# A change to a kernel

A Trainium2 kernel in raw Bass for eight cores. Each change is traced through the code before it is run; then its result is given, and at the end why.

## The inputs

From the reference program:

~~~python
kernel_name = 'mk_seq_postln_d1_jaxref_r4_085bc8'
~~~

The reference program's inputs, by name, type and shape, before any split over the cores:

~~~text
L0_attn_x: float32 [8, 1024, 256]
L0_attn_ln_gamma: float32 [256]
L0_attn_ln_beta: float32 [256]
L0_attn_Wq: float32 [256, 256]
L0_attn_bq: float32 [256]
L0_attn_Wk: float32 [256, 256]
L0_attn_bk: float32 [256]
L0_attn_Wv: float32 [256, 256]
L0_attn_bv: float32 [256]
L0_attn_Wo: float32 [256, 256]
L0_attn_bo: float32 [256]
L0_ffn_W_r: float32 [256, 256]
L0_ffn_W_k: float32 [256, 256]
L0_ffn_W_v: float32 [256, 256]
L0_ffn_mu_r: float32 [256]
L0_ffn_mu_k: float32 [256]
~~~

## The kernel

This version passes the check below. Parts that the changes do not touch are left out, as marked.

~~~python
from contextlib import ExitStack
import concourse.bass as bass
from concourse import mybir
F32 = mybir.dt.float32
F16 = mybir.dt.float16
I32 = mybir.dt.int32
ALU = mybir.AluOpType
ACT = mybir.ActivationFunctionType
AX = mybir.AxisListType
NCORES = 8
P = 128
L, D = 1024, 256
H, DH = 16, 16
HG = 4
NG = H // HG
NT = L // P
CH = 512
CT = CH // P
HALVES = L // CH
KC = D // P
PAIR = DH // 2
ROWS = PAIR * H
FEED = ((0, 2), (2, 4), (4, 6), (6, 7), (7, 8))
FEED_PLACE = ((0, 0), (1, 0), (0, 0), (1, 0), (1, 1))
BEFORE = {2: 0, 3: 1, 4: 1}
NE = len(FEED)
ET = max(t1 - t0 for t0, t1 in FEED)
ST = ET * P
EPS = 1e-5
QPART = (0, 0, 1)
KPART = (0, 1, 0)
SLOTS = len(QPART)
STACK = SLOTS * DH
SHIFT = 2
HALF = P // 2
PAIRS = H // 2
GP = HG // 2
MSCALE = 2.0 ** -14
MASKED, SELECT = -65504.0, 32768.0
TINY = 1e-30
EXPONENT_MASK = 0x7F800000
VW = 32
RING = 4
VECTORS = ("gamma", "beta", "bq", "bk", "bv", "mu_r", "mu_k")
GAMMA, BETA, BQ, BK, BV, MU_R, MU_K = range(len(VECTORS))
S1_BANKS, S2_BANKS, ACC, DENSE = (0, 1, 2, 7), (3, 4, 5), 6, 7
N1, N2 = len(S1_BANKS), len(S2_BANKS)
STAGES = [(t0, t1, g) for t0, t1 in ((0, CT), (CT, CT + ET), (CT + ET, NT)) for g in range(NG)]
NS = len(STAGES)
HALF_STAGES = sum(t0 < CT for t0, t1, g in STAGES)
WARM = 56
EARLY_BANKS = (S1_BANKS[2], ACC, DENSE, S2_BANKS[2], ACC, DENSE, S2_BANKS[2], DENSE)
START = 28.0
EARLY = 3
HUNGRY, STARVED, PATIENCE = 2.0, 0.8, 3.0
FIRST, LAST = ("split", "klow", "qlow"), ("x2",)
ORDER = {"S": ("T", "12!", "11!", "22!", "1!", "2!", "12", "D!", "P", "D"),
         "P": ("T", "12!", "11!", "22!", "1!", "2!", "P", "D!", "12", "D"),
         "D": ("T", "12!", "11!", "22!", "1!", "2!", "P", "D!", "12", "D")}
def packed(w):
    return [(0, 2), (1, 3)] if w <= CH // 2 else [(0,), (1,), (2,), (3,)]
def first_pass_items(t0, t1):
    out = []
    for t in range(t0, t1):
        for half in range(t // CT + 1):
            w = CH if half < t // CT else (t % CT + 1) * P
            out += [(t, half, heads, w, half == t // CT) for heads in packed(w)]
    return out
def second_pass_units(t0, t1):
    before, diagonal = list(range(t0)), list(range(t0, t1))
    order = before[:1]
    for j in range(max(t0, t1 - t0)):
        order += diagonal[j:j + 1] + before[1 + j:2 + j]
    return [(j, max(0, j - t0) * P, j >= t0) for j in order]
ITEMS = [first_pass_items(t0, t1) for t0, t1, g in STAGES]
UNITS = [(n, *u) for n, (t0, t1, g) in enumerate(STAGES) for u in second_pass_units(t0, t1)]
WIDTH = [(STAGES[n][1] - STAGES[n][0]) * P - o for n, j, o, _ in UNITS]
FIRST_UNIT = [min(U for U, u in enumerate(UNITS) if u[0] == n) for n in range(NS)]
LAST_UNIT = [max(U for U, u in enumerate(UNITS) if u[0] == n) for n in range(NS)]
DIAGONAL = [U for U, u in enumerate(UNITS) if u[3]]
ENTRIES = [(U, heads) for U in range(len(UNITS)) for heads in packed(WIDTH[U])]
PIECES = [(U, k) for U in range(len(UNITS)) for k in range(2 if WIDTH[U] > CH // 2 else 1)]
LAST_PIECE = [max(i for i, p in enumerate(PIECES) if p[0] == U) for U in range(len(UNITS))]
READY = [max(n for n, (t0, t1, g) in enumerate(STAGES) if t0 < FEED[e][1] <= t1) for e in range(NE)]
READ_BY = {"oturn": "onorm", "aturn": "atT", "oproj": "y", "yturn": "y1T", "kproj": "relu", "rproj": "gate",
           "kv": "ff"}
def attention_order():
# ... lines 88 to 93 left out
    cut, probs_read, acc_free = {}, [], START
# ... lines 95 to 98 left out
    def feed_forward(e):
        tiles = FEED[e][1] - FEED[e][0]
        wide = {"PE": 0.88, "ACT": 0.21, "DVE": 0.27, "POOL": 0.52}
        us = {k: v * tiles for k, v in wide.items()}
        early = e < EARLY
        return [
            (("aturn", e), "PE", 0.22 * tiles), (("atT", e), "ACT", us["ACT"] + 0.1), (("oproj", e), "PE", us["PE"]),
            (("y", e), "DVE", us["DVE"] + 0.1), (("moments1", e), "DVE", 0.5 * tiles), (("rdev1", e), "POOL", 1.4),
            (("ln1", e), *(("ACT", 0.6 * tiles) if early else ("DVE", 0.4 * tiles))),
            (("yturn", e), "PE", 0.22 * tiles), (("y1T", e), "ACT", us["ACT"] + 0.1),
            (("dx", e), *(("POOL", us["POOL"]) if early else ("DVE", us["DVE"] + 0.1))),
            (("xk", e), "DVE", 0.38 * tiles), (("kproj", e), "PE", us["PE"]), (("xr", e), "DVE", 0.38 * tiles),
            (("relu", e), "ACT", us["ACT"] + 0.1), (("square", e), "ACT", us["ACT"] + 0.1), (("rproj", e), "PE", us["PE"]),
            (("gate", e), "ACT", us["ACT"] + 0.1), (("kv", e), "PE", us["PE"]), (("ff", e), "DVE", us["DVE"] + 0.1),
            (("z", e), *(("POOL", us["POOL"]) if early else ("DVE", us["DVE"] + 0.1))),
            (("moments2", e), "DVE", 0.5 * tiles), (("rdev2", e), "POOL", 1.4),
            (("ln2", e), *(("ACT", 0.6 * tiles) if early else ("DVE", 0.4 * tiles))), (("out", e), "SP", 0.5)]
    def stage_maximum(n):
        return [(("highest", n), "DVE", 0.2)] * (STAGES[n][0] >= CT) + [
            (("split", n), "POOL", 0.9), (("mturn", n), "PE", 0.1), (("mrow", n), "DVE", 0.2),
            (("mwrite", n), "SP", 0.4), (("mload", n), "SP", 1.2)]
    landing = {"mwrite": 1.4, "mload": 2.4, "write": 2.2, "stack": 2.8}
    chains = [[START + 30 + 8 * e, [(("x2", e), "POOL", 1.0 * (FEED[e][1] - FEED[e][0]))]] for e in range(NE)]
# ... lines 122 to 126 left out
    def in_turn(step):
        return (step[0], step[1] - 1 if len(step) == 2 else None) not in ahead
    def done(step, start, end, chain):
        kind = step[0]
        for dense, reader in READ_BY.items():
# ... lines 132 to 149 left out
    for _ in range(200000):
# ... lines 151 to 185 left out
        U = ENTRIES[entries[entry]][0] if entry < len(ENTRIES) else 0
# ... lines 187 to 213 left out
        mode = kind_mode
        def stream(row, us):
            nonlocal at
            begin = max([at] + (array if row is None else [array[row]]))
            for r in (0, 1) if row is None else (row,):
                array[r] = begin + us
            at = begin + 0.004
            return begin + us
# ... lines 222 to 275 left out
STEPS, PARTNER = attention_order()
def slots(kinds, number):
    which = [s for s in STEPS if s[0] in kinds]
    return {s: (k % number, k // number) for k, s in enumerate(which)}
S1_SLOT = slots(("max", "mturn", *READ_BY), N1)
S2_SLOT = slots(("weights",), N2)
FIRST_MAX = {n: next(s for s in STEPS if s[0] == "max" and s[1] == n) for n in range(NS)}
FIRST_WEIGHTS = next(s for s in STEPS if s[0] == "weights")
def banks_read(which):
    return {slot: 1 + max(use for s, use in which if s == slot) for slot, _ in which}.items()
def stage_read(n):
    return banks_read([S1_SLOT["max", n, i] for i in range(len(ITEMS[n]))])
def weights_made(U):
    return banks_read([S2_SLOT["weights", i] for i, (V, _) in enumerate(ENTRIES) if V == U])
SECOND_PASS = min(i for i, s in enumerate(STEPS) if s[0] in ("weights", "pv", *READ_BY))
def program(nc, x, vectors, wq, wk, wv, bo, wo, wr, wkk, wvv, cos, sin, out):
    ctx = ExitStack()
    with ctx:
        scope = [ctx]
        def sb(name, shape, dt=F32):
            return scope[-1].enter_context(nc.sbuf_tensor(name, shape, dt))
        def dram(name, shape, dt):
            return nc.dram_tensor(name, shape, dt, kind="Internal").ap()
        def sem(name):
            return ctx.enter_context(nc.semaphore(name))
        banks = [ctx.enter_context(nc.psum_tensor(f"bank{i}", [P, CH], F32)) for i in range(8)]
# ... lines 302 to 336 left out
        y1T = sb("y1T", [P, KC, L + 1])
        NORM0, NORM1, NORM2 = 0, HALVES, HALVES + NE
        stats = sb("stats", [P, HALVES + 2 * NE, CT, 6])
        mv = sb("mv", [P, HALVES + 2 * NE, CT, 2])
        vare = sb("vare", [P, HALVES + 2 * NE, CT])
        rdev = sb("rdev", [P, HALVES + 2 * NE, CT])
# ... lines 343 to 363 left out
        y1 = sb("y1", [P, 2, ET, D])
        dx = sb("dx", [P, 2, KC, ST])
        xr = sb("xr", [P, 2, KC, ST])
        xk = sb("xk", [P, 2, KC, ST])
        r_sb = sb("r_sb", [P, 2, ET, D])
        ka = sb("ka", [P, 2, KC, ST])
        z = sb("z", [P, 2, ET, D])
        zo = sb("zo", [P, 2, ET, D])
# ... lines 372 to 379 left out
        s_out = [sem(f"out_written{e}") for e in range(NE)]
        WRITTEN = 16 * 2 * 2 * 2
        STACKED = 16 * 2 * 2
        MLOADED = 16 * 2
# ... lines 384 to 389 left out
        s_stats, s_mv0, s_mv1, s_mv2 = sem("stats"), sem("mean_var0"), sem("mean_var1"), sem("mean_var2")
        s_vare, s_rdev0, s_rdev1, s_rdev2 = sem("var_eps"), sem("rdev0"), sem("rdev1"), sem("rdev2")
# ... lines 392 to 403 left out
        s2_filled = [sem(f"second_scores{s}") for s in range(N2)]
        s2_read = [sem(f"weights_made{s}") for s in range(N2)]
        s_highest, s_mhighpart, s_split = sem("highest"), sem("max_high_part"), sem("max_split")
        s_awake = sem("kept_awake")
        s_cut, s_pv = sem("diagonal_cut"), sem("values_summed")
        s_osum, s_orec, s_onorm = sem("sums_out"), sem("sums_reciprocal"), sem("attention_normalised")
        s_y1, s_dx, s_xk, s_xr = sem("y1"), sem("dx"), sem("xk"), sem("xr")
        s_ka, s_z, s_zo = sem("ka"), sem("z"), sem("zo")
        def filled(step):
            slot, use = S1_SLOT[step]
            return s1_filled[slot], use + 1
        def read(step):
            slot, use = S1_SLOT[step]
            return s1_read[slot], use + 1
        def bank_of(step):
            return banks[S1_BANKS[S1_SLOT[step][0]]]
        def rows(step):
            return bank_of(step)[:, 0:width(step[1]) * KC].rearrange("p (t d) -> p t d", d=D)
        def turned_rows(step):
            return bank_of(step)[:, 0:width(step[1]) * KC].rearrange("p (k t) -> p k t", k=KC)
        def projected(n, c):
            return banks[(S1_BANKS if n == "k" else S2_BANKS)[c]]
        def tokens(u):
            return slice(u * CH, (u + 1) * CH)
        def step_tokens(e, shift=0):
            return slice(FEED[e][0] * P + shift, FEED[e][1] * P + shift)
        def step_tiles(e):
            return slice(*FEED[e])
        def tiles_of(e):
            return FEED[e][1] - FEED[e][0]
        def width(e):
            return tiles_of(e) * P
        def tiled(buffer, e):
            b, t = FEED_PLACE[e]
            return buffer[:, b, t:t + tiles_of(e)]
        def turned(buffer, e):
            b, t = FEED_PLACE[e]
            return buffer[:, b, :, t * P:t * P + width(e)]
        with nc.Block() as block:
            @block.sync
            def _(sp):
                def load_weight(n):
                    sp.dma_start(w_sb[n][:, :, :], weight[n].rearrange("(k p) n -> p k n", p=P)).then_inc(s_w[n], 16)
                def load_x(i, t0, t1):
                    sp.dma_start(x_sb[:, t0:t1, :], x[t0 * P:t1 * P].rearrange("(t p) d -> p t d", p=P)).then_inc(s_x[i], 16)
                def load_tables(u):
                    sp.dma_start(cos_sb[:, tokens(u)], cos[:, tokens(u)]).then_inc(s_table[u], 16)
                    sp.dma_start(sin_sb[:, tokens(u)], sin[:, tokens(u)]).then_inc(s_table[u], 16)
                def write_part(n, u, part):
                    made = (s_high, s_low)[part][n]
                    kept, which = (q_dram, QPART) if n == "q" else (k_dram, KPART)
                    held = [s for s in range(SLOTS) if which[s] == part]
                    step = held[1] - held[0] if len(held) > 1 else 1
                    for c in range(2):
                        sp.wait_ge(made, 2 * u + c + 1)
                        sp.dma_start(kept[u, held[0]:held[-1] + 1:step, c].rearrange("s p t -> p s t"),
                                     parts[n][:, u, part, c].unsqueeze(1).to_broadcast([P, len(held), CH]))\
                          .then_inc(s_written[u], 16)
                def load_stacks(u, g):
                    pairs = slice(g * GP, (g + 1) * GP)
                    sp.wait_ge(s_written[u], WRITTEN)
                    for odd in range(2):
                        rows_of = slice(odd * HALF, odd * HALF + STACK)
                        for stack, kept in ((k_st, k_dram), (q_st, q_dram)):
                            sp.dma_start(stack[rows_of, pairs, tokens(u)],
                                         kept[u].rearrange("s c (r h o) t -> o (s c r) h t", h=PAIRS, o=2)[odd, :, pairs, :])\
                              .then_inc(s_stack[u][g], 16)
                load_x(0, 0, 2)
                load_x(1, 2, CT)
                sp.dma_start(col[:, :, :].rearrange("p n k -> p (n k)"), vectors).then_inc(s_vectors, 16)
                load_weight("k")
                load_weight("q")
                load_x(2, CT, NT)
                load_tables(0)
                load_weight("o")
                sp.dma_start(bo_row[:, :], bo).then_inc(s_bo, 16)
                load_weight("v")
                load_tables(1)
                sp.wait_ge(s_mask, 2)
                sp.dma_start(mask[HALF:P], mask[0:HALF]).then_inc(s_maskcopy, 16)
                sp.wait_ge(s_onesrow, 1)
                for odd in range(2):
                    sp.dma_start(k_st[odd * HALF + STACK:odd * HALF + STACK + SHIFT].rearrange("s h (u t) -> s (h u) t", t=CH),
# ... lines 487 to 493 left out
                for step in STEPS:
# ... lines 495 to 499 left out
                    elif kind == "mwrite":
# ... lines 501 to 503 left out
                        slot, use = S1_SLOT["mturn", n]
                        sp.wait_ge(s1_read[slot], use + 1)
                        sp.dma_start(m_dram[n, 0:number], mturn[0:number, n % 2, :]).then_inc(s_mwrite[n], 16)
                    elif kind == "mload":
                        n = step[1]
                        t0, t1, g = STAGES[n]
                        sp.wait_ge(s_mwrite[n], 16)
                        for odd in range(2):
                            sp.dma_start(q_st[odd * HALF + STACK:odd * HALF + STACK + SHIFT, g * GP:(g + 1) * GP, t0 * P:t1 * P],
                                         m_dram[n, 0:SHIFT * HG * (t1 - t0)]
                                         .rearrange("(s h o t) n -> o s h (t n)", s=SHIFT, h=GP, o=2)[odd])\
                              .then_inc(s_mload[n], 16)
                    elif kind == "out":
                        e = step[1]
                        sp.wait_ge(s_zo, e + 1)
                        sp.dma_start(out[step_tokens(e)].rearrange("(t p) d -> p t d", p=P), tiled(zo, e))\
                          .then_inc(s_out[e], 16)
                for e in range(NE):
                    sp.wait_ge(s_out[e], 16)
            @block.gpsimd
            def _(pool):
                constant = [0]
                def link(ins):
                    constant[0] += 1
                    ins.then_inc(s_const, 1)
                    pool.wait_ge(s_const, constant[0])
                variances = [0]
                def reciprocal_deviation(norm, i, tiles, moments, done):
                    n = norm + i
                    pool.wait_ge(moments, i + 1)
                    variances[0] += 1
                    pool.tensor_scalar(vare[:, n, 0:tiles], mv[:, n, 0:tiles, 1], EPS, 1.0, ALU.add, ALU.mult)\
                        .then_inc(s_vare, 1)
                    pool.wait_ge(s_vare, variances[0])
                    pool.tensor_tensor(rdev[:, n, 0:tiles], vare[:, n, 0:tiles], exponent[:, 0:tiles], ALU.pow)\
                        .then_inc(done, 1)
                shifts = [0]
                def normal_shift(norm, i, tiles, rdev_done):
                    n = norm + i
                    shifts[0] += 2
                    pool.wait_ge(rdev_done, i + 1)
                    pool.tensor_tensor(shift[:, n, 0:tiles], mv[:, n, 0:tiles, 0], rdev[:, n, 0:tiles], ALU.mult)\
                        .then_inc(s_shift, 1)
                    pool.wait_ge(s_shift, shifts[0] - 1)
                    pool.tensor_scalar(shift[:, n, 0:tiles], shift[:, n, 0:tiles], -1.0, 1.0, ALU.mult, ALU.mult)\
                        .then_inc(s_shift, 1)
                def late_low(n, c):
                    pool.wait_ge(s_high[n], 2 + c + 1)
                    pool.tensor_tensor(parts[n][:, 1, 1, c], rot[n][:, c, :], parts[n][:, 1, 0, c], ALU.subtract)\
                        .then_inc(s_low[n], 1)
                pool.memset(exponent[:, :], -0.5).then_inc(s_exponent, 1)
                link(pool.memset(ident[:, :], 0.0))
                pool.affine_select(out=ident[:, :], in_=ident[:, :], compare_op=ALU.not_equal, fill=1.0,
# ... lines 557 to 592 left out
                link(pool.tensor_copy(ident16[:, :], ident[:, :]))
                pool.memset(y1T[:, :, 0:1], 0.0).then_inc(s_zero, 1)
                pool.wait_ge(s_w["vv"], 16)
                pool.tensor_scalar(w_sb["vv"][:, :, :], w_sb["vv"][:, :, :], 0.5, 1.0, ALU.mult, ALU.mult).then_inc(s_halved, 1)
                for step in STEPS:
                    kind = step[0]
                    if kind == "cut":
                        U = step[1]
                        for slot, number in weights_made(U):
                            pool.wait_ge(s2_read[slot], number)
                        tile = probs[:, U % RING, :, 0:P]
                        pool.affine_select(out=tile, in_=tile, compare_op=ALU.is_ge, fill=0.0, base=0,
                                           pattern=[[0, HG], [1, P]], channel_multiplier=-1).then_inc(s_cut, 1)
                    elif kind == "rdev1":
                        reciprocal_deviation(NORM1, step[1], tiles_of(step[1]), s_mv1, s_rdev1)
                        if step[1] < EARLY:
                            normal_shift(NORM1, step[1], tiles_of(step[1]), s_rdev1)
                    elif kind == "rdev2":
                        reciprocal_deviation(NORM2, step[1], tiles_of(step[1]), s_mv2, s_rdev2)
                        if step[1] < EARLY:
                            normal_shift(NORM2, step[1], tiles_of(step[1]), s_rdev2)
                    elif kind in ("klow", "qlow"):
                        late_low(kind[0], step[1])
                    elif kind == "split":
                        n = step[1]
                        t0, t1, g = STAGES[n]
                        m = HG * (t1 - t0)
# ... lines 620 to 628 left out
                        highest = mhigh[:, n % 2, 0:m] if t0 >= CT else mx[:, n % 2, 0, 0:m]
                        pool.tensor_scalar(mnegative[:, 0:m], highest, -MSCALE, 1.0, ALU.mult, ALU.mult).then_inc(s_negative, 1)
                        pool.wait_ge(s_negative, n + 1)
                        pool.tensor_copy(mparts[:, 0:m], mnegative[:, 0:m]).then_inc(s_mhighpart, 1)
                        pool.wait_ge(s_mhighpart, n + 1)
                        pool.tensor_tensor(mparts[:, m:2 * m], mnegative[:, 0:m], mparts[:, 0:m], ALU.subtract)\
                            .then_inc(s_split, 1)
                    elif kind == "z" and step[1] < EARLY:
                        e = step[1]
                        pool.wait_ge(*read(("kv", e)))
                        pool.tensor_tensor(tiled(z, e), tiled(z, e), tiled(y1, e), ALU.add).then_inc(s_z, 1)
                    elif kind == "x2":
                        e = step[1]
                        tokens_e = x_sb[:, step_tiles(e), :]
                        pool.wait_ge(s_xn, HALVES)
                        pool.wait_ge(s_biasout, 1)
                        pool.tensor_tensor(tokens_e, tokens_e, tokens_e, ALU.add).then_inc(s_doubled, 1)
                        pool.wait_ge(s_doubled, e + 1)
                        pool.tensor_tensor(tokens_e, tokens_e, bias[:, :].unsqueeze(1).to_broadcast([P, tiles_of(e), D]),
                                           ALU.add).then_inc(s_x2, 1)
                    elif kind == "dx" and step[1] < EARLY:
                        e = step[1]
                        pool.wait_ge(*read(("yturn", e)))
                        pool.wait_ge(s_zero, 1)
                        if e in BEFORE:
                            pool.wait_ge(s_xr, BEFORE[e] + 1)
                        pool.tensor_tensor(turned(dx, e), y1T[:, :, step_tokens(e, 1)], y1T[:, :, step_tokens(e)],
                                           ALU.subtract).then_inc(s_dx, 1)
            @block.vector
            def _(dve):
                counted = [0]
                def moments(norm, i, src, tiles, done):
                    n = norm + i
                    for t in range(tiles):
                        ins = dve.bn_stats(stats[:, n, t, :], src[:, t, :])
                    counted[0] += 1
                    ins.then_inc(s_stats, 1)
                    dve.wait_ge(s_stats, counted[0])
                    for t in range(tiles):
                        ins = dve.bn_aggr(mv[:, n, t, :], stats[:, n, t, :])
                    ins.then_inc(done, 1)
                def normalise(norm, i, src, dst, tiles, moments_done, rdev_done, done):
                    n = norm + i
                    dve.wait_ge(moments_done, i + 1)
                    dve.wait_ge(rdev_done, i + 1)
                    for t in range(tiles):
                        ins = dve.tensor_scalar(dst[:, t, :], src[:, t, :], mv[:, n, t, 0:1], rdev[:, n, t:t + 1],
                                                ALU.subtract, ALU.mult)
                    ins.then_inc(done, 1)
                def products(n, u, c):
                    bank = projected(n, c)
                    b = col[:, BQ if n == "q" else BK, c:c + 1]
                    dve.wait_ge(s_proj[n], 2 * u + c + 1)
                    for table, dst in ((late_cos[n] if u else cos_sb[:, tokens(u)], mulc),
                                       (late_sin[n] if u else sin_sb[:, tokens(u)], muls)):
                        ins = dve.scalar_tensor_tensor(out=dst[:, c, :], in0=bank[:, :], scalar=b, in1=table[:, :],
                                                       op0=ALU.add, op1=ALU.mult)
                    ins.then_inc(s_mul[n], 1)
                def rotate(n, u):
                    dve.wait_ge(s_mul[n], 2 * u + 2)
                    dve.tensor_tensor(rot[n][:, 0, :], mulc[:, 0, :], muls[:, 1, :], ALU.subtract).then_inc(s_rot[n], 1)
                    dve.tensor_tensor(rot[n][:, 1, :], muls[:, 0, :], mulc[:, 1, :], ALU.add).then_inc(s_rot[n], 1)
                def low_part(n):
                    sigma = scale[:, 0:1] if n == "q" else scale[:, 1:2]
                    for c in range(2):
                        dve.wait_ge(s_rot[n], c + 1)
                        dve.wait_ge(s_high[n], c + 1)
                        dve.scalar_tensor_tensor(out=parts[n][:, 0, 1, c], in0=rot[n][:, c, :], scalar=sigma,
                                                 in1=parts[n][:, 0, 0, c], op0=ALU.mult, op1=ALU.subtract)\
                           .then_inc(s_low[n], 1)
                def sum_bounds():
                    dve.wait_ge(s_boundsum, 1)
                    dve.tensor_reduce(bound[:, :], banks[S2_BANKS[2]][:, 0:2 * (2 * KC + 1)].rearrange("p (n j) -> p n j", n=2),
                                      AX.X, ALU.add).then_inc(s_bound, 1)
                def finish_scales():
                    dve.wait_ge(s_root, 1)
                    dve.scalar_tensor_tensor(out=ratio[:, :], in0=root[:, 0:1], scalar=DH ** -0.25, in1=root[:, 1:2],
                                             op0=ALU.mult, op1=ALU.mult).then_inc(s_scalestep, 1)
                    dve.wait_ge(s_scalestep, 1)
                    dve.tensor_scalar(scale[:, 0:1].bitcast(I32), ratio[:, :].bitcast(I32), EXPONENT_MASK, None,
                                      ALU.bitwise_and).then_inc(s_scalestep, 1)
                    dve.wait_ge(s_scalestep, 2)
                    dve.reciprocal(ratio[:, :], scale[:, 0:1]).then_inc(s_scalestep, 1)
                    dve.wait_ge(s_scalestep, 3)
                    dve.tensor_scalar(scale[:, 1:2], ratio[:, :], DH ** -0.5, 1.0, ALU.mult, ALU.mult).then_inc(s_scale, 1)
                dve.wait_ge(s_x[0], 16)
                dve.wait_ge(s_x[1], 16)
# ... lines 716 to 745 left out
                for step in STEPS:
# ... lines 747 to 780 left out
                    elif kind == "onorm":
                        n = step[1]
                        t0, t1, g = STAGES[n]
                        tiles = t1 - t0
                        dve.wait_ge(*filled(("oturn", n)))
                        by_query = bank_of(("oturn", n))[:, 0:tiles * P].rearrange("p (t h w) -> p t h w", h=HG, w=VW)
                        reciprocal = orec[:, n, 0:tiles * HG].rearrange("p (t h) -> p t h", h=HG)
# ... lines 788 to 792 left out
                           .then_inc(s1_read[S1_SLOT["oturn", n][0]], 1)
                    elif kind == "y":
                        e = step[1]
                        dve.wait_ge(*filled(("oproj", e)))
                        dve.wait_ge(s_x2, e + 1)
                        if e in BEFORE:
                            dve.wait_ge(s_y1, BEFORE[e] + 1)
                        dve.tensor_tensor(tiled(y, e), x_sb[:, step_tiles(e), :], rows(("oproj", e)), ALU.add)\
                           .then_inc(s1_read[S1_SLOT["oproj", e][0]], 1)
                    elif kind == "moments1":
                        e = step[1]
                        dve.wait_ge(*read(("oproj", e)))
                        moments(NORM1, e, tiled(y, e), tiles_of(e), s_mv1)
                    elif kind == "ln1" and step[1] >= EARLY:
                        e = step[1]
                        if e in BEFORE:
                            dve.wait_ge(s_z, BEFORE[e] + 1)
                            dve.wait_ge(*filled(("yturn", BEFORE[e])))
                        normalise(NORM1, e, tiled(y, e), tiled(y1, e), tiles_of(e), s_mv1, s_rdev1, s_y1)
                    elif kind == "dx" and step[1] >= EARLY:
                        e = step[1]
                        dve.wait_ge(*read(("yturn", e)))
                        dve.wait_ge(s_xr, BEFORE[e] + 1)
                        dve.tensor_tensor(turned(dx, e), y1T[:, :, step_tokens(e, 1)],
                                          y1T[:, :, step_tokens(e)], ALU.subtract).then_inc(s_dx, 1)
                    elif kind in ("xk", "xr"):
                        e = step[1]
                        dst, mu, used, made = (xk, MU_K, "kproj", s_xk) if kind == "xk" else (xr, MU_R, "rproj", s_xr)
                        dve.wait_ge(s_dx, e + 1)
                        if e in BEFORE:
                            dve.wait_ge(*filled((used, BEFORE[e])))
                        for k in range(KC):
                            ins = dve.scalar_tensor_tensor(out=turned(dst, e)[:, k, :], in0=turned(dx, e)[:, k, :],
                                                           scalar=col[:, mu, k:k + 1], in1=y1T[:, k, step_tokens(e)],
                                                           op0=ALU.mult, op1=ALU.add)
                        ins.then_inc(made, 1)
                    elif kind == "ff":
                        e = step[1]
                        dve.wait_ge(*filled(("kv", e)))
                        dve.wait_ge(*read(("rproj", e)))
                        if e in BEFORE:
                            dve.wait_ge(s_zo, BEFORE[e] + 1)
                        dve.scalar_tensor_tensor(out=tiled(z, e), in0=tiled(r_sb, e), scalar=1.0,
                                                 in1=rows(("kv", e)), op0=ALU.add, op1=ALU.mult)\
                           .then_inc(s1_read[S1_SLOT["kv", e][0]], 1)
                    elif kind == "z" and step[1] >= EARLY:
                        e = step[1]
                        dve.wait_ge(*read(("kv", e)))
                        dve.tensor_tensor(tiled(z, e), tiled(z, e), tiled(y1, e), ALU.add).then_inc(s_z, 1)
                    elif kind == "moments2":
                        e = step[1]
                        dve.wait_ge(s_z, e + 1)
                        moments(NORM2, e, tiled(z, e), tiles_of(e), s_mv2)
                    elif kind == "ln2" and step[1] >= EARLY:
                        e = step[1]
                        if e in BEFORE:
                            dve.wait_ge(s_out[BEFORE[e]], 16)
                        normalise(NORM2, e, tiled(z, e), tiled(zo, e), tiles_of(e), s_mv2, s_rdev2, s_zo)
            @block.scalar
            def _(act):
                def turn_out(u):
                    for k in range(KC):
                        act.wait_ge(s_turned, KC * u + k + 1)
                        act.activation(xnT[:, u, k, :], banks[(ACC, DENSE)[k]][:, :], ACT.Identity,
                                       bias=col[:, BETA, k:k + 1], scale=col[:, GAMMA, k:k + 1]).then_inc(s_xnT, 1)
                def normalise(norm, i, src, dst, tiles, shifts, done):
                    n = norm + i
                    act.wait_ge(s_shift, shifts)
                    for t in range(tiles):
                        ins = act.activation(dst[:, t, :], src[:, t, :], ACT.Identity, bias=shift[:, n, t:t + 1],
                                             scale=rdev[:, n, t:t + 1])
                    ins.then_inc(done, 1)
                shifts_made, number_made = {}, 2
                for step in STEPS:
                    if step[0] in ("rdev1", "rdev2") and step[1] < EARLY:
                        number_made += 2
                        shifts_made[step] = number_made
                def high(n, u):
                    sigma = 1.0 if u else scale[:, 0:1] if n == "q" else scale[:, 1:2]
                    act.wait_ge(s_scale, 1)
                    for c in range(2):
                        act.wait_ge(s_rot[n], 2 * u + c + 1)
                        act.activation(parts[n][:, u, 0, c], rot[n][:, c, :], ACT.Identity, scale=sigma).then_inc(s_high[n], 1)
                def values_out(t):
                    act.wait_ge(s_values, t + 1)
                    act.activation(v_pad[:, t, :, 0:DH], banks[EARLY_BANKS[t]][:, 0:D].rearrange("p (h d) -> p h d", h=H),
                                   ACT.Identity).then_inc(s_valuesout, 1)
# ... lines 880 to 907 left out
                for step in STEPS:
# ... lines 909 to 914 left out
                        act.wait_ge(s2_filled[slot], use + 1)
                        if U >= RING:
                            act.wait_ge(s_pv, LAST_PIECE[U - RING] + 1)
                        act.activation(probs[:, U % RING, heads[0]:heads[-1] + 1:2, 0:w],
                                       banks[S2_BANKS[slot]][:, 0:w * len(heads)]
                                       .rearrange("p (h t) -> p h t", h=len(heads)), ACT.Exp).then_inc(s2_read[slot], 1)
                    elif kind == "ln1" and step[1] < EARLY:
                        e = step[1]
                        act.wait_ge(s_rdev1, e + 1)
                        if e in BEFORE:
                            act.wait_ge(s_z, BEFORE[e] + 1)
                            act.wait_ge(*filled(("yturn", BEFORE[e])))
                        normalise(NORM1, e, tiled(y, e), tiled(y1, e), tiles_of(e), shifts_made["rdev1", e], s_y1)
                    elif kind == "ln2" and step[1] < EARLY:
                        e = step[1]
                        act.wait_ge(s_rdev2, e + 1)
                        if e in BEFORE:
                            act.wait_ge(s_out[BEFORE[e]], 16)
                        normalise(NORM2, e, tiled(z, e), tiled(zo, e), tiles_of(e), shifts_made["rdev2", e], s_zo)
                    elif kind == "osum":
                        n = step[1]
                        w = (STAGES[n][1] - STAGES[n][0]) * P
                        act.wait_ge(s_pv, LAST_PIECE[LAST_UNIT[n]] + 1)
                        if n >= 2:
                            act.wait_ge(*filled(("oturn", n - 2)))
                        act.activation(osum[:, n % 2, 0:w], banks[ACC][:, 0:w], ACT.Identity).then_inc(s_osum, 1)
                    elif kind == "atT":
                        e = step[1]
                        act.wait_ge(*filled(("aturn", e)))
                        if e == 0:
                            act.wait_ge(s_written[1], WRITTEN)
                            act.wait_ge(s_values, NT)
                        if e in BEFORE:
                            act.wait_ge(*filled(("oproj", BEFORE[e])))
                        act.activation(turned(atT, e), turned_rows(("aturn", e)), ACT.Identity)\
                           .then_inc(s1_read[S1_SLOT["aturn", e][0]], 1)
                    elif kind == "y1T":
                        e = step[1]
                        act.wait_ge(*filled(("yturn", e)))
                        act.activation(y1T[:, :, step_tokens(e, 1)], turned_rows(("yturn", e)), ACT.Identity)\
                           .then_inc(s1_read[S1_SLOT["yturn", e][0]], 1)
                    elif kind == "relu":
                        e = step[1]
                        act.wait_ge(*filled(("kproj", e)))
                        if e in BEFORE:
                            act.wait_ge(*filled(("kv", BEFORE[e])))
                        act.activation(turned(ka, e), turned_rows(("kproj", e)), ACT.Relu)\
                           .then_inc(s1_read[S1_SLOT["kproj", e][0]], 1)
                    elif kind == "square":
                        e = step[1]
                        act.wait_ge(*read(("kproj", e)))
                        act.activation(turned(ka, e), turned(ka, e), ACT.Square).then_inc(s_ka, 1)
                    elif kind == "gate":
                        e = step[1]
                        act.wait_ge(*filled(("rproj", e)))
                        if e in BEFORE:
                            act.wait_ge(*read(("kv", BEFORE[e])))
                        act.activation(tiled(r_sb, e), rows(("rproj", e)), ACT.Tanh, scale=0.5)\
                           .then_inc(s1_read[S1_SLOT["rproj", e][0]], 1)
            @block.tensor
            def _(pe):
                def turn(u):
                    pe.wait_ge(s_xn, u + 1)
                    for k in range(KC):
                        for t in range(CT):
                            ins = pe.transpose(banks[(ACC, DENSE)[k]][:, t * P:(t + 1) * P], xn[:, t, k * P:(k + 1) * P], ident[:, :])
                        ins.then_inc(s_turned, 1)
                def project(n, u, c):
                    bank = projected(n, c)
                    for k in range(KC):
                        ins = pe.matmul(bank[:, :], w_sb[n][:, k, c * P:(c + 1) * P], xnT[:, u, k, :],
                                        start=(k == 0), stop=(k == KC - 1))
                    ins.then_inc(s_proj[n], 1)
                def rows_times(bank, src, w, tiles=ET):
                    for t in range(tiles):
                        for k in range(KC):
                            ins = pe.matmul(bank[:, t * D:(t + 1) * D], src[:, k, t * P:(t + 1) * P], w_sb[w][:, k, :],
                                            start=(k == 0), stop=(k == KC - 1))
                    return ins
                def values(t):
                    b = EARLY_BANKS[t]
                    earlier = [r for r in range(t) if EARLY_BANKS[r] == b]
                    if earlier:
                        pe.wait_ge(s_valuesout, earlier[-1] + 1)
                    u, at = divmod(t, CT)
                    rows_times(banks[b], xnT[:, u, :, at * P:(at + 1) * P], "v", 1).then_inc(s_values, 1)
# ... lines 1001 to 1041 left out
                def opened(step):
                    slot, use = S1_SLOT[step]
                    if use:
                        pe.wait_ge(s1_read[slot], use)
                    return bank_of(step)
                def fill_done(step):
                    return s1_filled[S1_SLOT[step][0]]
                stacks, masked = set(), []
                def open_scores(step):
                    if step[0] == "max":
                        n, i = step[1:]
                        t, half, heads, w, diagonal = ITEMS[n][i]
                        g = STAGES[n][2]
                        for u in range(t // CT + 1):
                            if (u, g) not in stacks:
                                stacks.add((u, g))
                                pe.wait_ge(s_stack[u][g], STACKED)
                        if diagonal and not masked:
                            masked.append(True)
                            pe.wait_ge(s_mask, 2)
                            pe.wait_ge(s_maskcopy, 16)
                        slot, use = S1_SLOT[step]
                        if use:
                            pe.wait_ge(s1_read[slot], use)
                    else:
                        i = step[1]
                        U, heads = ENTRIES[i]
                        n = UNITS[U][0]
                        if U == FIRST_UNIT[n]:
                            pe.wait_ge(s_mload[n], MLOADED)
                        if step == FIRST_WEIGHTS:
                            pe.wait_ge(s_ones, 32)
                            if awake[0]:
                                pe.wait_ge(s_awake, awake[0])
                            pe.wait_ge(s_mul["q"], 4)
                        slot, use = S2_SLOT[step]
                        if use:
                            pe.wait_ge(s2_read[slot], use)
                def matmuls(step):
                    if step[0] == "max":
                        _, _, heads, _, diagonal = ITEMS[step[1]][step[2]]
                        return len(heads) + 2 * diagonal
                    return len(ENTRIES[step[1]][1])
# ... lines 1085 to 1117 left out
                def scores(step, k):
                    (first_scores if step[0] == "max" else second_scores)(step, k)
                awake = [0]
                def keep_awake():
                    for base, bank in ((0, S2_BANKS[2]), (HALF, ACC)):
                        ins = pe.matmul(banks[bank][:, :], q_st[base:base + STACK, 0, 0:P], k_st[base:base + STACK, 0, 0:CH],
                                        start=True, stop=True, skip_group_check=True)
                        if bank != ACC:
                            ins.then_inc(s_awake, 1)
                            awake[0] += 1
                begun = set()
                for step in STEPS:
                    kind = step[0]
                    if kind in ("max", "weights"):
# ... lines 1132 to 1135 left out
                        for k in range(max(matmuls(step), matmuls(also) if also else 0)):
                            if k < matmuls(step):
                                scores(step, k)
                            if also and k == 0:
                                begun.add(also)
                                open_scores(also)
                            if also and k < matmuls(also):
                                scores(also, k)
                        if kind == "max" and STEPS.index(step) < SECOND_PASS and not also:
                            keep_awake()
                    elif kind == "mturn":
                        n = step[1]
                        number = SHIFT * HG * (STAGES[n][1] - STAGES[n][0])
                        slot, use = S1_SLOT[step]
                        pe.wait_ge(s_split, n + 1)
                        pe.wait_ge(s1_read[slot], use)
                        pe.transpose(banks[S1_BANKS[slot]][0:number, 0:P // 2].bitcast(F16), mparts[:, 0:number],
                                     ident16[:, :]).then_inc(s1_filled[slot], 1)
                    elif kind == "pv":
# ... lines 1155 to 1162 left out
                        if part == 0:
# ... lines 1164 to 1166 left out
                            if diagonal:
                                pe.wait_ge(s_cut, DIAGONAL.index(U) + 1)
                        for h in range(HG):
                            ins = pe.matmul(banks[ACC][VW * h:VW * (h + 1), o + part * w:o + (part + 1) * w],
# ... lines 1171 to 1191 left out
                    elif kind == "oproj":
                        e = step[1]
                        pe.wait_ge(*read(("aturn", e)))
                        rows_times(opened(step), turned(atT, e), "o", tiles_of(e)).then_inc(fill_done(step), 1)
                    elif kind == "yturn":
                        e = step[1]
                        pe.wait_ge(s_y1, e + 1)
                        bank = opened(step)
                        for k in range(KC):
                            for t in range(tiles_of(e)):
                                at = k * width(e) + t * P
                                ins = pe.transpose(bank[:, at:at + P], tiled(y1, e)[:, t, k * P:(k + 1) * P], ident[:, :])
                        ins.then_inc(fill_done(step), 1)
                    elif kind == "kproj":
                        e = step[1]
                        pe.wait_ge(s_xk, e + 1)
                        pe.wait_ge(s_w["kk"], 16)
                        bank = opened(step)
# ... lines 1210 to 1214 left out
                    elif kind == "rproj":
                        e = step[1]
                        pe.wait_ge(s_xr, e + 1)
                        pe.wait_ge(s_w["r"], 16)
                        rows_times(opened(step), turned(xr, e), "r", tiles_of(e)).then_inc(fill_done(step), 1)
                    elif kind == "kv":
                        e = step[1]
                        pe.wait_ge(s_ka, e + 1)
                        pe.wait_ge(s_halved, 1)
                        rows_times(opened(step), turned(ka, e), "vv", tiles_of(e)).then_inc(fill_done(step), 1)
def rotary_tables():
    import numpy as np
    inv = (np.float32(1.0) / np.power(np.float32(10000.0), np.arange(0, DH, 2, dtype=np.float32) / np.float32(DH)))
    angle = (np.arange(L, dtype=np.float32)[:, None] * inv.astype(np.float32)[None, :]).astype(np.float32)
    angle = angle.astype(np.float64).T
    return [np.repeat(f(angle), H, axis=0).astype(np.float32) for f in (np.cos, np.sin)]
def kernel(**inputs):
# ... lines 1232 to 1234 left out
    def pairs_apart(a):
        a = np.asarray(a)
        return np.ascontiguousarray(np.swapaxes(a.reshape(*a.shape[:-1], H, PAIR, 2), -1, -3).reshape(a.shape))
# ... lines 1238 to 1249 left out
    for name, v in shared.items():
        v = np.ascontiguousarray(v)
        arrays[f"in_{name}"] = v
        aps[name] = nc.dram_tensor(f"in_{name}", v.shape, mybir.dt.from_np(v.dtype), kind="ExternalInput").ap()
    aps["x"] = nc.dram_tensor("in_x", (L, D), F32, kind="ExternalInput").ap()
    aps["out"] = nc.dram_tensor("out_0", (L, D), F32, kind="ExternalOutput").ap()
# ... lines 1256 to 1260 left out
~~~

## The check

Each version is built for the chip and then run in the instruction-level simulator with its race detector on. The run must end, and the outputs must be finite and agree with the reference within bounds. A version can fail by a data race, a semaphore race, a deadlock, NaN or inf, wrong values, a read of memory that it has not written, or a refusal by the build. The simulator fills memory that was never written with NaN and refuses most reads of bytes that still belong to an earlier tile.

## Change 1, to the kernel above

~~~diff
--- before.py
+++ after.py
@@ -52,11 +52,11 @@
 EARLY_BANKS = (S1_BANKS[2], ACC, DENSE, S2_BANKS[2], ACC, DENSE, S2_BANKS[2], DENSE)
 START = 28.0
 EARLY = 3
-HUNGRY, STARVED, PATIENCE = 2.0, 0.8, 3.0
+HUNGRY, STARVED, PATIENCE = 1.37, 1.1, 6.9
 FIRST, LAST = ("split", "klow", "qlow"), ("x2",)
-ORDER = {"S": ("T", "12!", "11!", "22!", "1!", "2!", "12", "D!", "P", "D"),
-         "P": ("T", "12!", "11!", "22!", "1!", "2!", "P", "D!", "12", "D"),
-         "D": ("T", "12!", "11!", "22!", "1!", "2!", "P", "D!", "12", "D")}
+ORDER = {"S": ("T", "12!", "11!", "22!", "1!", "12", "D!", "P", "2!", "D"),
+         "P": ("T", "12!", "11!", "D!", "12", "22!", "1!", "P", "2!", "D"),
+         "D": ("12!", "D!", "22!", "P", "1!", "T", "2!", "12", "D", "11!")}
 def packed(w):
     return [(0, 2), (1, 3)] if w <= CH // 2 else [(0,), (1,), (2,), (3,)]
 def first_pass_items(t0, t1):
@@ -407,8 +407,8 @@
         s_awake = sem("kept_awake")
         s_cut, s_pv = sem("diagonal_cut"), sem("values_summed")
         s_osum, s_orec, s_onorm = sem("sums_out"), sem("sums_reciprocal"), sem("attention_normalised")
-        s_y1, s_dx, s_xk, s_xr = sem("y1"), sem("dx"), sem("xk"), sem("xr")
-        s_ka, s_z, s_zo = sem("ka"), sem("z"), sem("zo")
+        s_xk, s_xr, s_ka = sem("xk"), sem("xr"), sem("ka")
+        s_y1, s_dx, s_z, s_zo = ([sem(f"{n}{e}") for e in range(NE)] for n in ("y1", "dx", "z", "zo"))
         def filled(step):
             slot, use = S1_SLOT[step]
             return s1_filled[slot], use + 1
@@ -515,7 +515,7 @@
                               .then_inc(s_mload[n], 16)
                     elif kind == "out":
                         e = step[1]
-                        sp.wait_ge(s_zo, e + 1)
+                        sp.wait_ge(s_zo[e], 1)
                         sp.dma_start(out[step_tokens(e)].rearrange("(t p) d -> p t d", p=P), tiled(zo, e))\
                           .then_inc(s_out[e], 16)
                 for e in range(NE):
@@ -636,7 +636,7 @@
                     elif kind == "z" and step[1] < EARLY:
                         e = step[1]
                         pool.wait_ge(*read(("kv", e)))
-                        pool.tensor_tensor(tiled(z, e), tiled(z, e), tiled(y1, e), ALU.add).then_inc(s_z, 1)
+                        pool.tensor_tensor(tiled(z, e), tiled(z, e), tiled(y1, e), ALU.add).then_inc(s_z[e], 1)
                     elif kind == "x2":
                         e = step[1]
                         tokens_e = x_sb[:, step_tiles(e), :]
@@ -653,7 +653,7 @@
                         if e in BEFORE:
                             pool.wait_ge(s_xr, BEFORE[e] + 1)
                         pool.tensor_tensor(turned(dx, e), y1T[:, :, step_tokens(e, 1)], y1T[:, :, step_tokens(e)],
-                                           ALU.subtract).then_inc(s_dx, 1)
+                                           ALU.subtract).then_inc(s_dx[e], 1)
             @block.vector
             def _(dve):
                 counted = [0]
@@ -796,7 +796,7 @@
                         dve.wait_ge(*filled(("oproj", e)))
                         dve.wait_ge(s_x2, e + 1)
                         if e in BEFORE:
-                            dve.wait_ge(s_y1, BEFORE[e] + 1)
+                            dve.wait_ge(s_y1[BEFORE[e]], 1)
                         dve.tensor_tensor(tiled(y, e), x_sb[:, step_tiles(e), :], rows(("oproj", e)), ALU.add)\
                            .then_inc(s1_read[S1_SLOT["oproj", e][0]], 1)
                     elif kind == "moments1":
@@ -806,19 +806,19 @@
                     elif kind == "ln1" and step[1] >= EARLY:
                         e = step[1]
                         if e in BEFORE:
-                            dve.wait_ge(s_z, BEFORE[e] + 1)
+                            dve.wait_ge(s_z[BEFORE[e]], 1)
                             dve.wait_ge(*filled(("yturn", BEFORE[e])))
-                        normalise(NORM1, e, tiled(y, e), tiled(y1, e), tiles_of(e), s_mv1, s_rdev1, s_y1)
+                        normalise(NORM1, e, tiled(y, e), tiled(y1, e), tiles_of(e), s_mv1, s_rdev1, s_y1[e])
                     elif kind == "dx" and step[1] >= EARLY:
                         e = step[1]
                         dve.wait_ge(*read(("yturn", e)))
                         dve.wait_ge(s_xr, BEFORE[e] + 1)
                         dve.tensor_tensor(turned(dx, e), y1T[:, :, step_tokens(e, 1)],
-                                          y1T[:, :, step_tokens(e)], ALU.subtract).then_inc(s_dx, 1)
+                                          y1T[:, :, step_tokens(e)], ALU.subtract).then_inc(s_dx[e], 1)
                     elif kind in ("xk", "xr"):
                         e = step[1]
                         dst, mu, used, made = (xk, MU_K, "kproj", s_xk) if kind == "xk" else (xr, MU_R, "rproj", s_xr)
-                        dve.wait_ge(s_dx, e + 1)
+                        dve.wait_ge(s_dx[e], 1)
                         if e in BEFORE:
                             dve.wait_ge(*filled((used, BEFORE[e])))
                         for k in range(KC):
@@ -831,23 +831,23 @@
                         dve.wait_ge(*filled(("kv", e)))
                         dve.wait_ge(*read(("rproj", e)))
                         if e in BEFORE:
-                            dve.wait_ge(s_zo, BEFORE[e] + 1)
+                            dve.wait_ge(s_zo[BEFORE[e]], 1)
                         dve.scalar_tensor_tensor(out=tiled(z, e), in0=tiled(r_sb, e), scalar=1.0,
                                                  in1=rows(("kv", e)), op0=ALU.add, op1=ALU.mult)\
                            .then_inc(s1_read[S1_SLOT["kv", e][0]], 1)
                     elif kind == "z" and step[1] >= EARLY:
                         e = step[1]
                         dve.wait_ge(*read(("kv", e)))
-                        dve.tensor_tensor(tiled(z, e), tiled(z, e), tiled(y1, e), ALU.add).then_inc(s_z, 1)
+                        dve.tensor_tensor(tiled(z, e), tiled(z, e), tiled(y1, e), ALU.add).then_inc(s_z[e], 1)
                     elif kind == "moments2":
                         e = step[1]
-                        dve.wait_ge(s_z, e + 1)
+                        dve.wait_ge(s_z[e], 1)
                         moments(NORM2, e, tiled(z, e), tiles_of(e), s_mv2)
                     elif kind == "ln2" and step[1] >= EARLY:
                         e = step[1]
                         if e in BEFORE:
                             dve.wait_ge(s_out[BEFORE[e]], 16)
-                        normalise(NORM2, e, tiled(z, e), tiled(zo, e), tiles_of(e), s_mv2, s_rdev2, s_zo)
+                        normalise(NORM2, e, tiled(z, e), tiled(zo, e), tiles_of(e), s_mv2, s_rdev2, s_zo[e])
             @block.scalar
             def _(act):
                 def turn_out(u):
@@ -922,15 +922,15 @@
                         e = step[1]
                         act.wait_ge(s_rdev1, e + 1)
                         if e in BEFORE:
-                            act.wait_ge(s_z, BEFORE[e] + 1)
+                            act.wait_ge(s_z[BEFORE[e]], 1)
                             act.wait_ge(*filled(("yturn", BEFORE[e])))
-                        normalise(NORM1, e, tiled(y, e), tiled(y1, e), tiles_of(e), shifts_made["rdev1", e], s_y1)
+                        normalise(NORM1, e, tiled(y, e), tiled(y1, e), tiles_of(e), shifts_made["rdev1", e], s_y1[e])
                     elif kind == "ln2" and step[1] < EARLY:
                         e = step[1]
                         act.wait_ge(s_rdev2, e + 1)
                         if e in BEFORE:
                             act.wait_ge(s_out[BEFORE[e]], 16)
-                        normalise(NORM2, e, tiled(z, e), tiled(zo, e), tiles_of(e), shifts_made["rdev2", e], s_zo)
+                        normalise(NORM2, e, tiled(z, e), tiled(zo, e), tiles_of(e), shifts_made["rdev2", e], s_zo[e])
                     elif kind == "osum":
                         n = step[1]
                         w = (STAGES[n][1] - STAGES[n][0]) * P
@@ -1141,8 +1141,9 @@
                                 open_scores(also)
                             if also and k < matmuls(also):
                                 scores(also, k)
-                        if kind == "max" and STEPS.index(step) < SECOND_PASS and not also:
-                            keep_awake()
+                        if kind == "max" and STEPS.index(step) < SECOND_PASS:
+                            for _ in range(2 if also else 1):
+                                keep_awake()
                     elif kind == "mturn":
                         n = step[1]
                         number = SHIFT * HG * (STAGES[n][1] - STAGES[n][0])
@@ -1195,7 +1196,7 @@
                         rows_times(opened(step), turned(atT, e), "o", tiles_of(e)).then_inc(fill_done(step), 1)
                     elif kind == "yturn":
                         e = step[1]
-                        pe.wait_ge(s_y1, e + 1)
+                        pe.wait_ge(s_y1[e], 1)
                         bank = opened(step)
                         for k in range(KC):
                             for t in range(tiles_of(e)):
~~~

### Trace

1. The diff in order.
 - Constants: `HUNGRY, STARVED, PATIENCE` and three `ORDER` rows; they feed `attention_order()`, so `STEPS`, `PARTNER`, `S1_SLOT` and `S2_SLOT` change.
 - Semaphores: `s_y1, s_dx, s_z, s_zo` become lists of five, one per feed `e`.
 - SP `out`: waits `s_zo[e]` for 1.
 - Pool `z` and `dx`: increment `s_z[e]`, `s_dx[e]`.
 - DVE `y`, `ln1`, `dx`, `xk`/`xr`, `ff`, `z`, `moments2`, `ln2`: the new names; waits become element `e` or `BEFORE[e]`, value 1.
 - ACT `ln1`, `ln2`: the same.
 - PE `max`: `keep_awake()` also follows a paired max, twice; banks 5 and 6, semaphore `s_awake`.
 - PE `yturn`: waits `s_y1[e]`.

2. Names and count. Each list has `NE` = 5 members, so 4 semaphores become 20, 16 more than before. The Trainium skill gives 256 per core. The printed allocations are below that: `s_out` 5, three `s2` pairs, the 20 of the lists and about 20 singles. Some declarations are left out, so the total is not formed. Every printed use of the four names is converted. `s_xk`, `s_xr` and `s_ka` keep their single form.

3. Who increments each new element? y1: ACT `ln1` for e = 0, 1, 2, DVE `ln1` for e = 3, 4, each ending in `ins.then_inc(done, 1)` on the last tile. dx and z: Pool for 0, 1, 2, DVE for 3, 4. zo: ACT, then DVE. Every element gets exactly one increment and every wait asks for 1. Under the old shared counter, two engines raised one semaphore and `e + 1` could depend on which arrived first. That ambiguity is now gone.

4. The old waits also implied all earlier feeds. Is one of those needed? `FEED_PLACE` puts e0 in buffer 0 tiles 0-1, e1 in buffer 1 tiles 0-1, e2 in buffer 0 tile pair, e3 in (1,0) and e4 in (1,1). So e2 reuses e0, while e3 and e4 each reuse half of e1, which is what `BEFORE = {2: 0, 3: 1, 4: 1}` says.
 - `y` at e=3 overwrites y of e1, whose last reader is `ln1` 1: `s_y1[1]` covers it. `moments1` of e1 ran on DVE and `ln1` 1 waited on `s_rdev1`, which follows it.
 - `ln1` at e=4 overwrites y1 of e1: readers are `z` 1 (`s_z[1]`) and `yturn` 1 (`filled`). Both are waited for.
 - `ff` at e=2 overwrites z of e0: `ln2` 0 finishes at `s_zo[0]`, and `z` and `moments2` precede it.
 - `xk` at e=3 reads dx just made under `s_dx[3]`.
Each buffer's predecessor is named directly, so the loss of the cumulative count takes away nothing.

5. y1T crosses feeds: `dx` of e reads `step_tokens(e)`, whose last 127 columns are of feed e and whose first comes from feed e-1 (column 0 is the memset for e0). For e=3 DVE waits `read(("yturn", 3))`. ACT wrote feed 2's columns earlier on its strict FIFO, and DVE's own `xk` 2 waited `s_dx[2]`, raised by Pool after `read(("yturn", 2))`. The crossing column is ordered by that chain.

6. Reordered steps and the remaining counted semaphores. `s_xr`, `s_xk`, `s_rdev1`, `s_mv1` still use `e + 1`. Printed `in_turn` requires the previous index of a kind not to be ahead, so each kind stays in e order, and each of these has one engine. ACT's shift thresholds are rebuilt from `STEPS` in the same order as Pool's `shifts[0] += 2`. They follow any order. `S1_SLOT` is also derived from `STEPS`, and each reuse waits `s1_read[slot]` for `use`.

7. Could the new `ORDER` deadlock? Every engine walks the same `STEPS`, which come from a timed simulation, so a step that consumes another's result should stand after it. Most of that loop is left out, including the readiness tests. The printed lines show no wait for a later step.

8. `keep_awake` after a paired max. It reads `q_st`/`k_st` partitions 0-47 and 64-111, pair 0, tokens 0-511. The first max is stage 0, g 0, and `open_scores` has waited `s_stack[0][0]` for `STACKED` = 64, which means all four loads. `mload` writes other partitions, 48-49 and 112-113. The operands are written before any call.

9. Banks 5 and 6 in a max-max pair: scores go to `S1_BANKS` 0, 1, 2, 7, so there is no overlap. The early `values` users of banks 5 and 6 are read by ACT; their closing waits are in left-out lines before the steps and are not guessed. The printed loop gives the unpaired call the same banks.

10. What if `also` is the first weights entry? `SECOND_PASS` is then that entry's index, the max just before it passes the test, and two calls are issued after `open_scores(also)` has waited `s_awake`. Those increments are never waited for. Does this clobber weights? Entry 0 uses slot 0, bank 3. Bank 5 is slot 2, the third weights entry. Stage 0 unit 0 is 512 wide, so `packed` gives single heads; if entries go in order the third is head 2, even, hence at row base 0 by the odd/even stack layout.

11. `keep_awake` writes bank 5 from base 0 too, with 48 rows. The skill's PSUM page warns about different row tiles writing one bank; here both are on the lower rows, and matmuls start and complete in program order. ACT reads bank 5 only after `s2_filled[2]`, raised by the later matmul. Bank 5 therefore holds the scores when it is read. `second_scores` is left out, so its exact row slice is inferred.

12. Bank 6: the last ACC matmul uses rows from 64; the first `pv` comes later on PE, contracts over all 128 key rows, which include those, and waits for probabilities. The ACC matmul never carried a semaphore, so PE order is what closes it. `osum` reads only after `s_pv`. Later maxes fail the index test, so no call falls inside accumulation.

13. The `s_awake` value: each call adds 1 in both code and `awake[0]`, before the wait in program order. An increment after the wait can only exceed it, and no later wait exists.

14. Weighing: the semaphore split is complete and each reuse is covered. The riskiest access is the paired `keep_awake` write to bank 5 beside the first weights, closed by the same lower row tile and the `s2_filled` raised after it in PE order. Remaining doubt lies in the hidden scheduler and early bank hand-over. The forecast is a pass.

Verdict before the run: it passes the check (chance of passing: 77 in 100).

### Result

The version passed the check. It also gave the right result on a Trainium2 chip.

## Why change 1 passed

A near version failed with a semaphore race:

~~~text
SemaphoreRace: DVE (I-1291) waits for semaphore $228 z >= 3, which can be met by Pool (I-591) (incremented it to 3) and also by DVE (I-1289) (incremented it to 4): on hardware the wait may pass after either.
~~~

From that version to this one (the hunks that bear on the fault; 15 others are left out):

~~~diff
--- before.py
+++ after.py
@@ -408,6 +408,6 @@
         s_cut, s_pv = sem("diagonal_cut"), sem("values_summed")
         s_osum, s_orec, s_onorm = sem("sums_out"), sem("sums_reciprocal"), sem("attention_normalised")
-        s_y1, s_dx, s_xk, s_xr = sem("y1"), sem("dx"), sem("xk"), sem("xr")
-        s_ka, s_z, s_zo = sem("ka"), sem("z"), sem("zo")
+        s_xk, s_xr, s_ka = sem("xk"), sem("xr"), sem("ka")
+        s_y1, s_dx, s_z, s_zo = ([sem(f"{n}{e}") for e in range(NE)] for n in ("y1", "dx", "z", "zo"))
         def filled(step):
             slot, use = S1_SLOT[step]
@@ -651,5 +637,5 @@
                         e = step[1]
                         pool.wait_ge(*read(("kv", e)))
-                        pool.tensor_tensor(tiled(z, e), tiled(z, e), tiled(y1, e), ALU.add).then_inc(s_z, 1)
+                        pool.tensor_tensor(tiled(z, e), tiled(z, e), tiled(y1, e), ALU.add).then_inc(s_z[e], 1)
                     elif kind == "x2":
                         e = step[1]
@@ -853,8 +839,8 @@
                         e = step[1]
                         dve.wait_ge(*read(("kv", e)))
-                        dve.tensor_tensor(tiled(z, e), tiled(z, e), tiled(y1, e), ALU.add).then_inc(s_z, 1)
+                        dve.tensor_tensor(tiled(z, e), tiled(z, e), tiled(y1, e), ALU.add).then_inc(s_z[e], 1)
                     elif kind == "moments2":
                         e = step[1]
-                        dve.wait_ge(s_z, e + 1)
+                        dve.wait_ge(s_z[e], 1)
                         moments(NORM2, e, tiled(z, e), tiles_of(e), s_mv2)
                     elif kind == "ln2" and step[1] >= EARLY:
~~~

The easiest place to break is `moments2` for feed 2. It must not read z before Pool's `z` step has added `y1`. `EARLY = 3` puts `z` 0, 1 and 2 on Pool and `z` 3 and 4 on DVE.

In the near version all five raised one `s_z`, and `dve.wait_ge(s_z, e + 1)` asked only for a number. Its message reports a DVE wait for z >= 3 that Pool (I-591, to 3) or DVE (I-1289, to 4) can meet. Of the printed waits on `s_z`, only `moments2` at e=2 asks for 3, since the `BEFORE` waits ask for 1 or 2. So I-1291 is likely that wait, with `z` 3 placed ahead of it on DVE. If DVE's increment lands before Pool's third, the count is already 3 while feed 2 is unfinished.

The rule behind the message: a wait races with an increment that it did not count, and by which it can also be met in place of a counted one, when that increment is ordered neither after the wait nor after the increments that the wait counted.

Here `s_z[e]` has one increment, and `dve.wait_ge(s_z[e], 1)` can be met only by that feed's producer. `s_y1`, `s_dx` and `s_zo` get the same form, so a new `ORDER` cannot bring this ambiguity back. The kernel before the change still shared `s_z`; likely its step order protected it, which the left-out scheduler decides.

The trace in hindsight. The forecast was right, and step 3 decided it: one increment per element, every wait for 1.

Step 5 is false in "whose last 127 columns are of feed e": feeds 0 to 2 are two tiles, 256 columns, so 255; 127 holds only for feeds 3 and 4. Step 8 is false in "tokens 0-511" for `q_st`: `q_st[base:base + STACK, 0, 0:P]` takes tokens 0-127; only `k_st` takes 0-511. Neither alters the finding.

Step 7 rested on the left-out scheduler, step 9 on left-out hand-over lines, and steps 10 and 11 on an inferred entry order and row slice. The simulator pass settles those doubts for this schedule; the chip's right result is one further observation.

To carry over. When a reordering lets one counting semaphore be raised by two engines, check each wait for an increment from the other engine that the wait does not count and that can arrive before those it counts; one semaphore per feed with a single increment closes that case.
